# A change to a kernel

A Trainium2 kernel in Tile. Each change is traced through the code before it is run; then its result is given, and at the end why.

## The inputs

From the reference program:

~~~python
kernel_name = 'mk_xattn_ffn_d2_seqx_r4_760c85'
~~~

The reference program's inputs, by name, type and shape:

~~~text
x: float32 [16, 256, 256]
ctx_1024: float32 [16, 256, 256]
L0_xattn_Wq: float32 [256, 256]
L0_xattn_Wkv: float32 [32, 256]
L0_xattn_Wc: float32 [256, 256]
L0_ffn_Wr: float32 [8, 256]
L0_ffn_W1: float32 [8, 256, 1024]
L0_ffn_b1: float32 [8, 1024]
L0_ffn_W2: float32 [8, 1024, 256]
L0_ffn_b2: float32 [8, 256]
L1_xattn_ln_gamma: float32 [256]
L1_xattn_ln_beta: float32 [256]
L1_xattn_w_q: float32 [256, 1024]
L1_xattn_w_kv: float32 [256, 2048]
L1_xattn_w_out: float32 [1024, 256]
L1_xattn_b_out: float32 [256]
L1_xattn_gate: float32 [1]
L1_ffn_Wc: float32 [256, 32, 4]
L1_ffn_bc: float32 [32, 4]
L1_ffn_W1: float32 [32, 4, 256, 32]
L1_ffn_b1: float32 [32, 4, 32]
L1_ffn_W2: float32 [32, 4, 256, 32]
L1_ffn_b2: float32 [32, 4, 256]
~~~

## The kernel

This version passes the check below. Parts that the changes do not touch are left out, as marked.

~~~python
from contextlib import ExitStack
import concourse.bass as bass
import concourse.tile as tile
from concourse import mybir
from concourse.bass import ts
from concourse.masks import make_identity
F32 = mybir.dt.float32
AF = mybir.ActivationFunctionType
ALU = mybir.AluOpType
AX = mybir.AxisListType
PSUM = bass.MemoryType.PSUM
P = 128
B, S, D = 16, 256, 256
NT = B * S // P
DC = D // P
EPS = 1e-5
H = 16
DH0 = 16
DH1 = 64
INNER = H * DH1
KVW = 2 * P + DH0
E0 = 8
HID = 1024
HC = HID // P
TG = 512
NG = B * S // TG
G = 32
NE, SETS, F = 32, 4, 32
ES = NE * SETS
QT = 8
QG = QT * P // G
class Net:
    def __init__(self, ctx, tc, a):
# ... lines 34 to 36 left out
        self.cst = ctx.enter_context(tc.tile_pool(name="cst", bufs=1))
        self.ident = self.cst.tile([P, P], F32, name="ident")
        make_identity(nc, self.ident)
        self.rev = self.cst.tile([P, S], F32, name="rev")
        nc.gpsimd.iota(
            self.rev, pattern=[[-1, S]], base=S, channel_multiplier=0,
            allow_small_or_imprecise_dtypes=True,
        )
        self.eps = self.cst.tile([P, 1], F32, name="eps")
        nc.gpsimd.memset(self.eps, EPS)
        self.x = []
        for b in range(B):
            t = self.cst.tile([P, 2, D], F32, name=f"x_{b}")
            self.x.append(t)
    def xt(self, i):
        return self.x[i // 2][:, i % 2, :]
    def psum_pools(self, ctx, name):
        tc = self.tc
        self.ps_lg = ctx.enter_context(tc.tile_pool(name=f"{name}_lg", bufs=2, space=PSUM))
        self.ps_tr = ctx.enter_context(tc.tile_pool(name=f"{name}_tr", bufs=2, space=PSUM))
        self.ps_mm = ctx.enter_context(tc.tile_pool(name=f"{name}_mm", bufs=2, space=PSUM))
    def evac(self, out, in_, scale=None):
        nc = self.nc
        self.flip ^= 1
        if self.flip:
            if scale is None:
                nc.vector.tensor_copy(out, in_)
            else:
                nc.vector.tensor_scalar(out, in_, scale, None, ALU.mult)
        else:
            nc.scalar.activation(out, in_, AF.Copy, scale=1.0 if scale is None else scale)
    def stats_tiles(self, pool, name):
        mv = pool.tile([P, NT, 2], F32, name=f"{name}_mv")
        rs = pool.tile([P, NT], F32, name=f"{name}_rs")
        return mv, rs
    def stats(self, pool, src, mv, i):
        nc = self.nc
        st = pool.tile([P, 6], F32, tag="bnst", name="bnst", bufs=4)
        nc.vector.bn_stats(st, src)
        nc.vector.bn_aggr(mv[:, i, :], st)
    def rstd(self, mv, rs, i0, i1):
        nc = self.nc
        nc.scalar.activation(rs[:, i0:i1], mv[:, i0:i1, 1], AF.Sqrt, bias=self.eps)
        nc.vector.reciprocal(rs[:, i0:i1], rs[:, i0:i1])
    def normed(self, out, src, mv, rs, i):
        self.nc.vector.tensor_scalar(
            out, src, mv[:, i, 0:1], rs[:, i : i + 1], ALU.subtract, ALU.mult
        )
    def attention(self, work, small, q, k, v, dh, pos, o):
        nc = self.nc
        for lt in range(2):
            for hg in range(H // 4):
                lg = self.ps_lg.tile([P, 4, S], F32, tag="lg", name="lg")
# ... lines 90 to 92 left out
                nmx = small.tile([P, 4], F32, tag="nmx", name="nmx")
                nc.vector.tensor_reduce(nmx, lg, AX.X, ALU.max, negate=True)
                ex = work.tile([P, 4, S], F32, tag="ex", name="ex")
                den = small.tile([P, 4], F32, tag="den", name="den")
# ... lines 97 to 102 left out
                rden = small.tile([P, 4], F32, tag="rden", name="rden")
                nc.vector.reciprocal(rden, den)
                exT = work.tile([P, 2, 4, P], F32, tag="exT", name="exT")
                for mc in range(2):
                    tr = self.ps_tr.tile([P, 4, P], F32, tag="tr", name="tr")
# ... lines 108 to 110 left out
                ov = self.ps_mm.tile([P, 4, dh], F32, tag="mm", name="ov")
# ... lines 112 to 118 left out
                nc.vector.tensor_tensor(
                    o[:, lt, ts(hg, 4), :], ov,
                    rden.unsqueeze(2).to_broadcast([P, 4, dh]), ALU.mult,
                )
    def layer0_attention(self, mv1):
        nc, tc, a = self.nc, self.tc, self.a
        with ExitStack() as ctx:
            self.psum_pools(ctx, "a")
            wp = ctx.enter_context(tc.tile_pool(name="a_w", bufs=1))
            work = ctx.enter_context(tc.tile_pool(name="a_work", bufs=3))
            big = ctx.enter_context(tc.tile_pool(name="a_big", bufs=2))
            small = ctx.enter_context(tc.tile_pool(name="a_small", bufs=6))
# ... lines 131 to 135 left out
            wq = wp.tile([P, DC, D], F32, name="wq")
            nc.gpsimd.dma_start(wq, a["L0_WqT"].rearrange("(c p) e -> p c e", p=P))
            wc = wp.tile([P, DC, D], F32, name="wc")
            nc.gpsimd.dma_start(wc, a["L0_WcT"].rearrange("(c p) e -> p c e", p=P))
            wkv = wp.tile([P, DC, 2 * DH0], F32, name="wkv")
            nc.gpsimd.dma_start(wkv, a["L0_WkvT"].rearrange("(c p) e -> p c e", p=P))
            wkp = wp.tile([P, DC, KVW], F32, name="wkp")
# ... lines 143 to 157 left out
            for b in range(B):
                xb, ctxT = self.x[b], self.ctxT[b]
                xn = work.tile([P, 2, D], F32, tag="xn", name="xn")
                for t in range(2):
                    self.normed(xn[:, t, :], xb[:, t, :], mv, rs, 2 * b + t)
                xnT = work.tile([P, DC, S], F32, tag="xnT", name="xnT")
                tr = self.ps_tr.tile([P, DC, 2, P], F32, tag="tr", name="tr")
# ... lines 165 to 168 left out
                qT = big.tile([P, DC, S], F32, tag="qT", name="qT")
                mm = self.ps_mm.tile([P, DC, S], F32, tag="mm", name="mm")
# ... lines 171 to 177 left out
                kvp = big.tile([P, 2, KVW], F32, tag="kvp", name="kvp")
                for mc in range(2):
                    mm = self.ps_mm.tile([P, KVW], F32, tag="mm", name="mm")
# ... lines 181 to 186 left out
                sc = self.ps_mm.tile([P, 2, S], F32, tag="mm", name="sc")
# ... lines 188 to 193 left out
                best = small.tile([P, 2], F32, tag="best", name="best")
                nc.vector.tensor_reduce(best, sc, AX.X, ALU.max)
                key = work.tile([P, 2, S], F32, tag="key", name="key")
# ... lines 197 to 201 left out
                first = small.tile([P, 2], F32, tag="first", name="first")
                nc.vector.tensor_reduce(first, key, AX.X, ALU.max)
                hot = work.tile([P, 2, S], F32, tag="hot", name="hot")
# ... lines 205 to 208 left out
                hotT = big.tile([P, 2, S], F32, tag="hotT", name="hotT")
                tr = self.ps_tr.tile([P, 2, 2, P], F32, tag="tr", name="tr")
# ... lines 211 to 214 left out
                kT = big.tile([P, 2, S], F32, tag="kT", name="kT")
                mm = self.ps_mm.tile([P, 2, S], F32, tag="mm", name="mm")
# ... lines 217 to 223 left out
                vv = big.tile([P, 2, DH0], F32, tag="vv", name="vv")
                mm = self.ps_mm.tile([P, 2, DH0], F32, tag="mm", name="mm")
# ... lines 226 to 232 left out
                o = big.tile([P, 2, H, DH0], F32, tag="o", name="o")
# ... lines 234 to 241 left out
                oT = big.tile([P, DC, S], F32, tag="oT", name="oT")
                tr = self.ps_tr.tile([P, DC, 2, P], F32, tag="tr", name="tr")
# ... lines 244 to 248 left out
                mm = self.ps_mm.tile([P, 2, D], F32, tag="mm", name="mm")
                for t in range(2):
                    for c in range(DC):
# ... lines 252 to 254 left out
                        )
                nc.vector.tensor_tensor(xb, xb, mm, ALU.add)
                for t in range(2):
                    self.stats(small, xb[:, t, :], mv1, 2 * b + t)
    def layer0_experts(self, mv1, rs1, mv2):
        nc, tc, a = self.nc, self.tc, self.a
        with ExitStack() as ctx:
            ps_h = ctx.enter_context(tc.tile_pool(name="b_psh", bufs=4, space=PSUM))
            ps_y = ctx.enter_context(tc.tile_pool(name="b_psy", bufs=4, space=PSUM))
            keep = ctx.enter_context(tc.tile_pool(name="b_keep", bufs=1))
            wp = ctx.enter_context(tc.tile_pool(name="b_w", bufs=2))
            hp = ctx.enter_context(tc.tile_pool(name="b_h", bufs=2))
            work = ctx.enter_context(tc.tile_pool(name="b_work", bufs=3))
            small = ctx.enter_context(tc.tile_pool(name="b_small", bufs=4))
            wr = keep.tile([P, DC, E0], F32, name="wr")
            nc.gpsimd.dma_start(wr, a["L0_WrT"].rearrange("(c p) e -> p c e", p=P))
            b1 = keep.tile([P, E0, HC], F32, name="b1")
            nc.gpsimd.dma_start(b1, a["L0_b1T"].rearrange("p (e h) -> p e h", h=HC))
            b2 = keep.tile([E0, D], F32, name="b2")
            nc.gpsimd.dma_start(b2, a["L0_b2"])
            self.rstd(mv1, rs1, 0, NT)
            xnT = []
            rl = keep.tile([P, NT, E0], F32, name="rl")
            for g in range(NG):
                xT = keep.tile([P, DC, TG], F32, name=f"xnT_{g}")
                xnT.append(xT)
                trs = []
                for c in range(DC):
                    tr = ps_h.tile([P, TG // P, P], F32, tag="h", name=f"tr{c}")
                    trs.append(tr)
                for t in range(TG // P):
                    i = g * (TG // P) + t
                    xn = work.tile([P, D], F32, tag="xn", name="xn")
                    self.normed(xn, self.xt(i), mv1, rs1, i)
                    for c in range(DC):
                        nc.tensor.transpose(trs[c][:, t, :], xn[:, ts(c, P)], self.ident)
                for c in range(DC):
                    self.evac(xT[:, c, :], trs[c].rearrange("p t l -> p (t l)"))
                lo = ps_y.tile([P, TG // P, E0], F32, tag="y", name="lo")
                for t in range(TG // P):
                    for c in range(DC):
                        nc.tensor.matmul(
                            lo[:, t, :], xT[:, c, ts(t, P)], wr[:, c, :],
                            start=(c == 0), stop=(c == DC - 1),
                        )
                self.evac(rl[:, ts(g, TG // P), :], lo)
            comb = self.top2(keep, small, rl)
            for b in range(B):
                ct = ps_y.tile([P, 2, P], F32, tag="y", name="ct")
                for t in range(2):
                    nc.tensor.matmul(
                        ct[0:E0, t, :], comb[:, 2 * b + t, :], self.ident, start=True, stop=True
                    )
                cT = small.tile([E0, 2, P], F32, tag="cT", name="cT", bufs=2)
                self.evac(cT, ct[0:E0])
                bb = ps_y.tile([P, 2, D], F32, tag="y", name="bb")
                for t in range(2):
                    nc.tensor.matmul(bb[:, t, :], cT[:, t, :], b2, start=True, stop=True)
                nc.vector.tensor_tensor(self.x[b], self.x[b], bb, ALU.add)
            for e in range(E0):
                w1 = wp.tile([P, DC, HID], F32, tag="w1", name="w1")
                nc.sync.dma_start(w1, a["L0_W1"][e].rearrange("(c p) h -> p c h", p=P))
                w2 = wp.tile([P, HC, D], F32, tag="w2", name="w2")
                nc.sync.dma_start(w2, a["L0_W2"][e].rearrange("(c p) d -> p c d", p=P))
                for g in range(NG):
                    hT = hp.tile([P, HC, TG], F32, tag="hT", name="hT")
                    for hc in range(HC):
                        ph = ps_h.tile([P, TG], F32, tag="h", name="ph")
                        for c in range(DC):
                            nc.tensor.matmul(
                                ph, w1[:, c, ts(hc, P)], xnT[g][:, c, :],
                                start=(c == 0), stop=(c == DC - 1),
                            )
                        nc.scalar.activation(
                            hT[:, hc, :], ph, AF.Gelu, bias=b1[:, e, hc : hc + 1]
                        )
                    for t in range(TG // P):
                        i = g * (TG // P) + t
                        py = ps_y.tile([P, D], F32, tag="y", name="py")
                        for hc in range(HC):
                            nc.tensor.matmul(
                                py, hT[:, hc, ts(t, P)], w2[:, hc, :],
                                start=(hc == 0), stop=(hc == HC - 1),
                            )
                        xi = self.xt(i)
                        nc.vector.scalar_tensor_tensor(
                            xi, py, comb[:, i, e : e + 1], xi, ALU.mult, ALU.add
                        )
                        if e == E0 - 1:
                            self.stats(small, xi, mv2, i)
    def top2(self, keep, small, rl):
        nc = self.nc
        shape = [P, NT, E0]
        rev = self.rev[:, 0:E0].unsqueeze(1).to_broadcast(shape)
        def wide(t):
            return t.unsqueeze(2).to_broadcast(shape)
        def tmp(name):
            return keep.tile([P, NT], F32, name=name)
        mx, sm = tmp("r_mx"), tmp("r_sm")
        nc.vector.tensor_reduce(mx, rl, AX.X, ALU.max)
        pr = keep.tile(shape, F32, name="r_pr")
        nc.vector.tensor_tensor(pr, rl, wide(mx), ALU.subtract)
        nc.scalar.activation(pr, pr, AF.Exp)
        nc.vector.tensor_reduce(sm, pr, AX.X, ALU.add)
        nc.vector.reciprocal(sm, sm)
        nc.vector.tensor_tensor(pr, pr, wide(sm), ALU.mult)
        comb = keep.tile(shape, F32, name="r_comb")
        left = keep.tile(shape, F32, name="r_left")
        hit = keep.tile(shape, F32, name="r_hit")
        top, first = tmp("r_top"), tmp("r_first")
        for n in range(2):
            src = pr if n == 0 else left
            nc.vector.tensor_reduce(top, src, AX.X, ALU.max)
            nc.vector.tensor_tensor(hit, src, wide(top), ALU.is_equal)
            nc.vector.tensor_tensor(hit, hit, rev, ALU.mult)
            nc.vector.tensor_reduce(first, hit, AX.X, ALU.max)
            nc.vector.tensor_tensor(hit, hit, wide(first), ALU.is_equal)
            if n == 0:
                nc.vector.scalar_tensor_tensor(left, hit, -2.0, pr, ALU.mult, ALU.add)
                nc.vector.tensor_tensor(comb, hit, pr, ALU.mult)
            else:
                nc.vector.tensor_tensor(hit, hit, pr, ALU.mult)
                nc.vector.tensor_tensor(comb, comb, hit, ALU.add)
        return comb
    def load_layer1_attention(self, pool):
        nc, a = self.nc, self.a
        self.w_q = pool.tile([P, DC, INNER], F32, name="w_q")
        nc.gpsimd.dma_start(self.w_q, a["L1_w_q"].rearrange("(c p) n -> p c n", p=P))
        self.w_kv = pool.tile([P, DC, 2 * INNER], F32, name="w_kv")
        nc.gpsimd.dma_start(self.w_kv, a["L1_w_kv"].rearrange("(c p) n -> p c n", p=P))
        self.w_out = pool.tile([P, INNER // P, D], F32, name="w_out")
        nc.gpsimd.dma_start(self.w_out, a["L1_w_out"].rearrange("(c p) n -> p c n", p=P))
        self.gamma = pool.tile([P, DC], F32, name="gamma")
        nc.gpsimd.dma_start(self.gamma, a["L1_gammaT"])
        self.beta = pool.tile([P, DC], F32, name="beta")
        nc.gpsimd.dma_start(self.beta, a["L1_betaT"])
        self.b_out = pool.tile([P, D], F32, name="b_out")
        nc.gpsimd.dma_start(self.b_out, a["L1_b_out"].partition_broadcast(P))
        self.gate = pool.tile([P, 1], F32, name="gate")
        nc.gpsimd.dma_start(self.gate, a["L1_gate"].partition_broadcast(P))
    def layer1_attention(self, mv2, mv3):
        nc, tc = self.nc, self.tc
        NC = INNER // P
        with ExitStack() as ctx:
            self.psum_pools(ctx, "c")
            keep = ctx.enter_context(tc.tile_pool(name="c_keep", bufs=1))
            work = ctx.enter_context(tc.tile_pool(name="c_work", bufs=2))
            big = ctx.enter_context(tc.tile_pool(name="c_big", bufs=2))
            one = ctx.enter_context(tc.tile_pool(name="c_one", bufs=1))
            small = ctx.enter_context(tc.tile_pool(name="c_small", bufs=6))
            rs2 = keep.tile([P, NT], F32, name="ln2_rs")
            self.rstd(mv2, rs2, 0, NT)
            mvi, rsi = self.stats_tiles(keep, "ln2i")
            for i in range(NT):
                y = work.tile([P, D], F32, tag="y", name="y")
                self.normed(y, self.xt(i), mv2, rs2, i)
                self.stats(small, y, mvi, i)
            self.rstd(mvi, rsi, 0, NT)
            tg = keep.tile([P, 1], F32, name="tg")
            nc.scalar.activation(tg, self.gate, AF.Tanh)
            for b in range(B):
                xb, ctxT = self.x[b], self.ctxT[b]
                kT = big.tile([P, NC, S], F32, tag="kT", name="kT")
                for n in range(0, NC, 2):
                    mm = self.ps_mm.tile([P, 2, S], F32, tag="mm", name="mm")
# ... lines 420 to 426 left out
                vv = big.tile([P, 2, INNER], F32, tag="vv", name="vv")
                for mc in range(2):
                    for n in range(2):
                        mm = self.ps_mm.tile([P, 512], F32, tag="mm", name="mm")
                        for c in range(DC):
# ... lines 432 to 435 left out
                            )
                        self.evac(vv[:, mc, ts(n, 512)], mm)
                xn = work.tile([P, 2, D], F32, tag="xn", name="xn")
                for t in range(2):
                    i = 2 * b + t
                    self.normed(xn[:, t, :], xb[:, t, :], mv2, rs2, i)
                    self.normed(xn[:, t, :], xn[:, t, :], mvi, rsi, i)
                xnT = work.tile([P, DC, S], F32, tag="xnT", name="xnT")
                tr = self.ps_tr.tile([P, DC, 2, P], F32, tag="tr", name="tr")
# ... lines 445 to 452 left out
                qT = big.tile([P, NC, S], F32, tag="qT", name="qT")
                for n in range(0, NC, 2):
                    mm = self.ps_mm.tile([P, 2, S], F32, tag="mm", name="mm")
# ... lines 456 to 462 left out
                o = one.tile([P, 2, H, DH1], F32, tag="o", name="o")
# ... lines 464 to 471 left out
                oT = one.tile([P, NC, S], F32, tag="oT", name="oT")
                for n in range(0, NC, 2):
                    tr = self.ps_tr.tile([P, 2, 2, P], F32, tag="tr", name="tr")
# ... lines 475 to 479 left out
                mm = self.ps_mm.tile([P, 2, D], F32, tag="mm", name="mm")
# ... lines 481 to 486 left out
                up = work.tile([P, 2, D], F32, tag="up", name="up")
# ... lines 488 to 493 left out
    def layer1_experts(self, mv3, out):
        nc, tc, a = self.nc, self.tc, self.a
        NGR = NT * P // G
        with ExitStack() as ctx:
            self.psum_pools(ctx, "d")
            keep = ctx.enter_context(tc.tile_pool(name="d_keep", bufs=1))
            wc = keep.tile([P, DC, ES], F32, name="wc")
            nc.sync.dma_start(wc, a["L1_Wc"].rearrange("(c p) n -> p c n", p=P))
            bc = keep.tile([ES, 1], F32, name="bc")
            nc.sync.dma_start(bc, a["L1_bc"])
            tie = keep.tile([ES, G], F32, name="tie")
            nc.sync.dma_start(tie, a["tie"].partition_broadcast(ES))
            b1 = keep.tile([P, NE], F32, name="b1")
            nc.sync.dma_start(b1, a["L1_b1T"])
            b2 = keep.tile([ES, D], F32, name="b2")
            nc.sync.dma_start(b2, a["L1_b2"])
            w2 = keep.tile([P, NE, D], F32, name="w2")
            permT = keep.tile([ES, NT * P], F32, name="permT")
            inner = keep.tile([P, NE, NGR], F32, name="inner")
            rs3 = keep.tile([P, NT], F32, name="ln3_rs")
            self.rstd(mv3, rs3, 0, NT)
            with ExitStack() as part:
                self.pick(part, wc, bc, tie, b1, w2, permT, inner, mv3, rs3)
            with ExitStack() as part:
                self.put_back(part, b2, w2, permT, inner, out)
    def pick(self, ctx, wc, bc, tie, b1, w2, permT, inner, mv3, rs3):
        nc, tc, a = self.nc, self.tc, self.a
        one = ctx.enter_context(tc.tile_pool(name="d_one", bufs=1))
        work = ctx.enter_context(tc.tile_pool(name="d_work", bufs=2))
        small = ctx.enter_context(tc.tile_pool(name="d_small", bufs=4))
        w1 = one.tile([P, DC, ES, F], F32, name="w1")
# ... lines 525 to 531 left out
        HT = TG // P
        wide = [ES, TG // G, G]
        for q in range(NT // QT):
            pk = one.tile([P, DC, ES, QG], F32, tag="pk", name="pk")
            for half in range(QT // HT):
                i0 = q * QT + half * HT
                xn = work.tile([P, HT, D], F32, tag="xn", name="xn")
                for t in range(HT):
                    self.normed(xn[:, t, :], self.xt(i0 + t), mv3, rs3, i0 + t)
                xT = work.tile([P, DC, TG], F32, tag="xT", name="xT")
                for c in range(DC):
                    tr = self.ps_tr.tile([P, HT, P], F32, tag="tr", name="tr")
# ... lines 544 to 546 left out
                mm = self.ps_mm.tile([ES, TG], F32, tag="mm", name="mm")
# ... lines 548 to 551 left out
                lo = work.tile(wide, F32, tag="lo", name="lo")
# ... lines 553 to 556 left out
                mx = small.tile([ES, TG // G], F32, tag="mx", name="mx")
# ... lines 558 to 563 left out
                perm = work.tile([P, HT, ES], F32, tag="perm", name="perm")
                tr = self.ps_tr.tile([P, HT, ES], F32, tag="tr", name="tr")
# ... lines 566 to 568 left out
                for t in range(HT):
                    for g0 in range(0, P // G, 2):
                        lg = self.ps_lg.tile([P, 2, 512], F32, tag="lg", name="lg")
# ... lines 572 to 584 left out
            for eh in range(2):
                mm = self.ps_mm.tile([P, NE // 2, QG], F32, tag="mm", name="mm")
# ... lines 587 to 601 left out
    def put_back(self, ctx, b2, w2, permT, inner, out):
        nc, tc = self.nc, self.tc
        NGR, GT = NT * P // G, P // G
        one = ctx.enter_context(tc.tile_pool(name="e_one", bufs=1))
        work = ctx.enter_context(tc.tile_pool(name="e_work", bufs=3))
        for c in range(DC):
            res = one.tile([P, NGR, ES], F32, tag="res", name="res")
            rv = res.rearrange("p g (e s) -> p s e g", s=SETS)
            EB = 512 // NGR
            for eb in range(NE // EB):
                for s0 in range(0, SETS, 2):
                    lg = self.ps_lg.tile([P, 2, EB, NGR], F32, tag="lg", name="lg")
# ... lines 614 to 622 left out
            for b in range(B):
                acc = self.ps_mm.tile([P, 2, P], F32, tag="mm", name="acc")
                for t in range(2):
                    i = 2 * b + t
                    tr = self.ps_tr.tile([ES, GT, P], F32, tag="tr", name="tr")
                    for g in range(GT):
                        nc.tensor.transpose(tr[:, g, :], res[:, i * GT + g, :], self.ident)
                    rr = work.tile([ES, GT, P], F32, tag="rr", name="rr")
# ... lines 631 to 642 left out
    def run(self, out):
        tc = self.tc
        mv1, rs1 = self.stats_tiles(self.cst, "ln1")
        mv2 = self.cst.tile([P, NT, 2], F32, name="ln2_mv")
        mv3 = self.cst.tile([P, NT, 2], F32, name="ln3_mv")
        with tc.tile_pool(name="ac", bufs=1) as ac:
            self.ctxT = []
            for b in range(B):
                t = ac.tile([P, DC, S], F32, name=f"ctxT_{b}")
                self.ctxT.append(t)
            self.layer0_attention(mv1)
            self.load_layer1_attention(ac)
            self.layer0_experts(mv1, rs1, mv2)
            self.layer1_attention(mv2, mv3)
        self.layer1_experts(mv3, out)
def network(tc, a, out):
    with ExitStack() as ctx:
        Net(ctx, tc, a).run(out)
def _laid_out(i):
    import numpy as np
    i = {k: np.asarray(v) for k, v in i.items()}
# ... lines 664 to 690 left out
def kernel(**inputs):
# ... lines 692 to 696 left out
    for name, v in _laid_out(inputs).items():
        v = np.ascontiguousarray(v)
        arrays[f"in_{name}"] = v
        args[name] = nc.dram_tensor(
            f"in_{name}", v.shape, mybir.dt.from_np(v.dtype), kind="ExternalInput"
        ).ap()
    out = nc.dram_tensor("out_x", (B, S, D), F32, kind="ExternalOutput").ap()
# ... lines 704 to 708 left out
~~~

## The check

Each version is built for the chip and then run in the instruction-level simulator with its race detector on. The run must end, and the outputs must be finite and agree with the reference within bounds. A version can fail by a data race, a semaphore race, a deadlock, NaN or inf, wrong values, a read of memory that it has not written, or a refusal by the build. The simulator fills memory that was never written with NaN and refuses most reads of bytes that still belong to an earlier tile. Tile gives a tile its slot at its first write; tiles of one tag take their slots in the order in which the code first writes them, while other ready work may be reordered; a deadlock over slots is found when the kernel is built.

## Change 1, to the kernel above

~~~diff
--- before.py
+++ after.py
@@ -1,10 +1,11 @@
-from contextlib import ExitStack
+from contextlib import ExitStack, nullcontext
 import concourse.bass as bass
 import concourse.tile as tile
 from concourse import mybir
 from concourse.bass import ts
 from concourse.masks import make_identity
 F32 = mybir.dt.float32
+I32 = mybir.dt.int32
 AF = mybir.ActivationFunctionType
 ALU = mybir.AluOpType
 AX = mybir.AxisListType
@@ -22,8 +23,11 @@
 E0 = 8
 HID = 1024
 HC = HID // P
+TOP = 2
+RT = 256
+REGION = B * S
+NPASS = (TOP * B * S + E0 * (RT - 1)) // RT
 TG = 512
-NG = B * S // TG
 G = 32
 NE, SETS, F = 32, 4, 32
 ES = NE * SETS
@@ -44,6 +48,8 @@
         )
         self.eps = self.cst.tile([P, 1], F32, name="eps")
         nc.gpsimd.memset(self.eps, EPS)
+        self.mhalf = self.cst.tile([P, 2], F32, name="mhalf")
+        nc.gpsimd.memset(self.mhalf, -0.5)
         self.x = []
         for b in range(B):
             t = self.cst.tile([P, 2, D], F32, name=f"x_{b}")
@@ -78,6 +84,11 @@
         nc = self.nc
         nc.scalar.activation(rs[:, i0:i1], mv[:, i0:i1, 1], AF.Sqrt, bias=self.eps)
         nc.vector.reciprocal(rs[:, i0:i1], rs[:, i0:i1])
+    def rstd2(self, mv, rs, i):
+        nc = self.nc
+        r = rs[:, i : i + 2]
+        nc.gpsimd.tensor_scalar(r, mv[:, i : i + 2, 1], EPS, None, ALU.add)
+        nc.gpsimd.tensor_tensor(r, r, self.mhalf, ALU.pow)
     def normed(self, out, src, mv, rs, i):
         self.nc.vector.tensor_scalar(
             out, src, mv[:, i, 0:1], rs[:, i : i + 1], ALU.subtract, ALU.mult
@@ -120,7 +131,7 @@
                     o[:, lt, ts(hg, 4), :], ov,
                     rden.unsqueeze(2).to_broadcast([P, 4, dh]), ALU.mult,
                 )
-    def layer0_attention(self, mv1):
+    def layer0_attention(self, mv1, rs1):
         nc, tc, a = self.nc, self.tc, self.a
         with ExitStack() as ctx:
             self.psum_pools(ctx, "a")
@@ -256,126 +267,246 @@
                 nc.vector.tensor_tensor(xb, xb, mm, ALU.add)
                 for t in range(2):
                     self.stats(small, xb[:, t, :], mv1, 2 * b + t)
-    def layer0_experts(self, mv1, rs1, mv2):
-        nc, tc, a = self.nc, self.tc, self.a
-        with ExitStack() as ctx:
-            ps_h = ctx.enter_context(tc.tile_pool(name="b_psh", bufs=4, space=PSUM))
-            ps_y = ctx.enter_context(tc.tile_pool(name="b_psy", bufs=4, space=PSUM))
-            keep = ctx.enter_context(tc.tile_pool(name="b_keep", bufs=1))
-            wp = ctx.enter_context(tc.tile_pool(name="b_w", bufs=2))
-            hp = ctx.enter_context(tc.tile_pool(name="b_h", bufs=2))
-            work = ctx.enter_context(tc.tile_pool(name="b_work", bufs=3))
-            small = ctx.enter_context(tc.tile_pool(name="b_small", bufs=4))
-            wr = keep.tile([P, DC, E0], F32, name="wr")
-            nc.gpsimd.dma_start(wr, a["L0_WrT"].rearrange("(c p) e -> p c e", p=P))
-            b1 = keep.tile([P, E0, HC], F32, name="b1")
-            nc.gpsimd.dma_start(b1, a["L0_b1T"].rearrange("p (e h) -> p e h", h=HC))
-            b2 = keep.tile([E0, D], F32, name="b2")
-            nc.gpsimd.dma_start(b2, a["L0_b2"])
-            self.rstd(mv1, rs1, 0, NT)
-            xnT = []
-            rl = keep.tile([P, NT, E0], F32, name="rl")
-            for g in range(NG):
-                xT = keep.tile([P, DC, TG], F32, name=f"xnT_{g}")
-                xnT.append(xT)
-                trs = []
-                for c in range(DC):
-                    tr = ps_h.tile([P, TG // P, P], F32, tag="h", name=f"tr{c}")
-                    trs.append(tr)
-                for t in range(TG // P):
-                    i = g * (TG // P) + t
-                    xn = work.tile([P, D], F32, tag="xn", name="xn")
-                    self.normed(xn, self.xt(i), mv1, rs1, i)
-                    for c in range(DC):
-                        nc.tensor.transpose(trs[c][:, t, :], xn[:, ts(c, P)], self.ident)
-                for c in range(DC):
-                    self.evac(xT[:, c, :], trs[c].rearrange("p t l -> p (t l)"))
-                lo = ps_y.tile([P, TG // P, E0], F32, tag="y", name="lo")
-                for t in range(TG // P):
-                    for c in range(DC):
-                        nc.tensor.matmul(
-                            lo[:, t, :], xT[:, c, ts(t, P)], wr[:, c, :],
-                            start=(c == 0), stop=(c == DC - 1),
-                        )
-                self.evac(rl[:, ts(g, TG // P), :], lo)
-            comb = self.top2(keep, small, rl)
-            for b in range(B):
-                ct = ps_y.tile([P, 2, P], F32, tag="y", name="ct")
-                for t in range(2):
-                    nc.tensor.matmul(
-                        ct[0:E0, t, :], comb[:, 2 * b + t, :], self.ident, start=True, stop=True
-                    )
-                cT = small.tile([E0, 2, P], F32, tag="cT", name="cT", bufs=2)
-                self.evac(cT, ct[0:E0])
-                bb = ps_y.tile([P, 2, D], F32, tag="y", name="bb")
-                for t in range(2):
-                    nc.tensor.matmul(bb[:, t, :], cT[:, t, :], b2, start=True, stop=True)
-                nc.vector.tensor_tensor(self.x[b], self.x[b], bb, ALU.add)
-            for e in range(E0):
-                w1 = wp.tile([P, DC, HID], F32, tag="w1", name="w1")
-                nc.sync.dma_start(w1, a["L0_W1"][e].rearrange("(c p) h -> p c h", p=P))
-                w2 = wp.tile([P, HC, D], F32, tag="w2", name="w2")
-                nc.sync.dma_start(w2, a["L0_W2"][e].rearrange("(c p) d -> p c d", p=P))
-                for g in range(NG):
-                    hT = hp.tile([P, HC, TG], F32, tag="hT", name="hT")
-                    for hc in range(HC):
-                        ph = ps_h.tile([P, TG], F32, tag="h", name="ph")
-                        for c in range(DC):
-                            nc.tensor.matmul(
-                                ph, w1[:, c, ts(hc, P)], xnT[g][:, c, :],
-                                start=(c == 0), stop=(c == DC - 1),
-                            )
-                        nc.scalar.activation(
-                            hT[:, hc, :], ph, AF.Gelu, bias=b1[:, e, hc : hc + 1]
-                        )
-                    for t in range(TG // P):
-                        i = g * (TG // P) + t
-                        py = ps_y.tile([P, D], F32, tag="y", name="py")
-                        for hc in range(HC):
-                            nc.tensor.matmul(
-                                py, hT[:, hc, ts(t, P)], w2[:, hc, :],
-                                start=(hc == 0), stop=(hc == HC - 1),
-                            )
-                        xi = self.xt(i)
-                        nc.vector.scalar_tensor_tensor(
-                            xi, py, comb[:, i, e : e + 1], xi, ALU.mult, ALU.add
-                        )
-                        if e == E0 - 1:
-                            self.stats(small, xi, mv2, i)
-    def top2(self, keep, small, rl):
+                self.route(work, small, b, mv1, rs1)
+    def routing_tiles(self, ctx):
+        nc, a = self.nc, self.a
+        keep = ctx.enter_context(self.tc.tile_pool(name="r_keep", bufs=1))
+        dram = ctx.enter_context(
+            self.tc.tile_pool(name="r_dram", bufs=1, space=bass.MemoryType.DRAM)
+        )
+        self.xs = dram.tile([E0 * REGION, D], F32, name="xs")
+        self.ys = dram.tile([E0 * REGION, D], F32, name="ys")
+        self.wr = keep.tile([P, DC, E0], F32, name="wr")
+        nc.gpsimd.dma_start(self.wr, a["L0_WrT"].rearrange("(c p) e -> p c e", p=P))
+        self.b2 = keep.tile([E0, D], F32, name="b2")
+        nc.gpsimd.dma_start(self.b2, a["L0_b2"])
+        self.pos = keep.tile([P, NT, TOP], I32, name="pos")
+        self.gates = keep.tile([P, NT, TOP], F32, name="gates")
+        self.base = keep.tile([P, E0], F32, name="base")
+        nc.gpsimd.memset(self.base, 0.0)
+        self.region = keep.tile([P, E0], F32, name="region")
+        nc.gpsimd.iota(
+            self.region, pattern=[[REGION, E0]], base=0, channel_multiplier=0,
+            allow_small_or_imprecise_dtypes=True,
+        )
+        self.ones = keep.tile([P, P], F32, name="ones")
+        nc.gpsimd.memset(self.ones, 1.0)
+        self.before = keep.tile([P, P], F32, name="before")
+        nc.gpsimd.affine_select(
+            self.before, self.ones, pattern=[[1, P]], compare_op=ALU.is_gt, fill=0.0,
+            base=0, channel_multiplier=-1,
+        )
+    def route(self, work, small, b, mv, rs):
         nc = self.nc
-        shape = [P, NT, E0]
-        rev = self.rev[:, 0:E0].unsqueeze(1).to_broadcast(shape)
+        shape = [P, 2, E0]
+        xb = self.x[b]
+        self.rstd2(mv, rs, 2 * b)
+        xn = work.tile([P, 2, D], F32, tag="rxn", name="rxn")
+        for t in range(2):
+            self.normed(xn[:, t, :], xb[:, t, :], mv, rs, 2 * b + t)
+        xnT = work.tile([P, DC, S], F32, tag="xnT", name="rxnT")
+        tr = self.ps_tr.tile([P, DC, 2, P], F32, tag="tr", name="tr")
+        for c in range(DC):
+            for t in range(2):
+                nc.tensor.transpose(tr[:, c, t, :], xn[:, t, ts(c, P)], self.ident)
+        self.evac(xnT, tr.rearrange("p c t l -> p c (t l)"))
+        lo = self.ps_mm.tile(shape, F32, tag="mm", name="lo")
+        for t in range(2):
+            for c in range(DC):
+                nc.tensor.matmul(
+                    lo[:, t, :], xnT[:, c, ts(t, P)], self.wr[:, c, :],
+                    start=(c == 0), stop=(c == DC - 1),
+                )
         def wide(t):
             return t.unsqueeze(2).to_broadcast(shape)
-        def tmp(name):
-            return keep.tile([P, NT], F32, name=name)
+        def tmp(name, sh=None):
+            return small.tile(sh or [P, 2], F32, tag=name, name=name, bufs=2)
         mx, sm = tmp("r_mx"), tmp("r_sm")
-        nc.vector.tensor_reduce(mx, rl, AX.X, ALU.max)
-        pr = keep.tile(shape, F32, name="r_pr")
-        nc.vector.tensor_tensor(pr, rl, wide(mx), ALU.subtract)
+        nc.vector.tensor_reduce(mx, lo, AX.X, ALU.max)
+        pr = tmp("r_pr", shape)
+        nc.vector.tensor_tensor(pr, lo, wide(mx), ALU.subtract)
         nc.scalar.activation(pr, pr, AF.Exp)
         nc.vector.tensor_reduce(sm, pr, AX.X, ALU.add)
         nc.vector.reciprocal(sm, sm)
         nc.vector.tensor_tensor(pr, pr, wide(sm), ALU.mult)
-        comb = keep.tile(shape, F32, name="r_comb")
-        left = keep.tile(shape, F32, name="r_left")
-        hit = keep.tile(shape, F32, name="r_hit")
-        top, first = tmp("r_top"), tmp("r_first")
-        for n in range(2):
-            src = pr if n == 0 else left
+        rev = self.rev[:, 0:E0].unsqueeze(1).to_broadcast(shape)
+        left, both, comb = tmp("r_left", shape), tmp("r_both", shape), tmp("r_comb", shape)
+        hits = []
+        for k in range(TOP):
+            src = pr if k == 0 else left
+            top = self.gates[:, 2 * b : 2 * b + 2, k]
+            hit, first = tmp(f"r_hit{k}", shape), tmp("r_first")
             nc.vector.tensor_reduce(top, src, AX.X, ALU.max)
             nc.vector.tensor_tensor(hit, src, wide(top), ALU.is_equal)
             nc.vector.tensor_tensor(hit, hit, rev, ALU.mult)
             nc.vector.tensor_reduce(first, hit, AX.X, ALU.max)
             nc.vector.tensor_tensor(hit, hit, wide(first), ALU.is_equal)
-            if n == 0:
+            if k == 0:
                 nc.vector.scalar_tensor_tensor(left, hit, -2.0, pr, ALU.mult, ALU.add)
-                nc.vector.tensor_tensor(comb, hit, pr, ALU.mult)
-            else:
-                nc.vector.tensor_tensor(hit, hit, pr, ALU.mult)
-                nc.vector.tensor_tensor(comb, comb, hit, ALU.add)
-        return comb
+            hits.append(hit)
+        nc.vector.tensor_tensor(both, hits[0], hits[1], ALU.add)
+        pf = self.ps_mm.tile([P, 3, E0], F32, tag="mm", name="pf")
+        nc.tensor.matmul(pf[:, 0, :], self.before, both[:, 0, :], start=True, stop=True)
+        nc.tensor.matmul(pf[:, 1, :], self.before, both[:, 1, :], start=True, stop=False)
+        nc.tensor.matmul(pf[:, 1, :], self.ones, both[:, 0, :], start=False, stop=True)
+        nc.tensor.matmul(pf[:, 2, :], self.ones, both[:, 0, :], start=True, stop=False)
+        nc.tensor.matmul(pf[:, 2, :], self.ones, both[:, 1, :], start=False, stop=True)
+        row = tmp("r_row", shape)
+        at = tmp("r_at", [P, E0])
+        nc.vector.tensor_tensor(at, self.base, self.region, ALU.add)
+        nc.vector.tensor_tensor(
+            row, pf[:, 0:2, :], at.unsqueeze(1).to_broadcast(shape), ALU.add
+        )
+        nc.vector.tensor_tensor(self.base, self.base, pf[:, 2, :], ALU.add)
+        for k in range(TOP):
+            one, ps = tmp("r_one", shape), tmp("r_ps")
+            nc.vector.tensor_tensor(one, hits[k], row, ALU.mult)
+            nc.vector.tensor_reduce(ps, one, AX.X, ALU.add)
+            nc.vector.tensor_copy(self.pos[:, 2 * b : 2 * b + 2, k], ps)
+        for t in range(2):
+            for k in range(TOP):
+                nc.gpsimd.indirect_dma_start(
+                    self.xs,
+                    bass.IndirectOffsetOnAxis(
+                        ap=self.pos[:, 2 * b + t, k : k + 1], axis=0
+                    ),
+                    xn[:, t, :], None,
+                )
+        nc.vector.tensor_tensor(both, both, pr, ALU.mult)
+        ct = self.ps_mm.tile([P, 2, P], F32, tag="mm", name="ct")
+        for t in range(2):
+            nc.tensor.matmul(ct[0:E0, t, :], both[:, t, :], self.ident, start=True, stop=True)
+        cT = small.tile([E0, 2, P], F32, tag="cT", name="cT", bufs=2)
+        self.evac(cT, ct[0:E0])
+        bb = self.ps_mm.tile([P, 2, D], F32, tag="mm", name="bb")
+        for t in range(2):
+            nc.tensor.matmul(bb[:, t, :], cT[:, t, :], self.b2, start=True, stop=True)
+        nc.vector.tensor_tensor(xb, xb, bb, ALU.add)
+    def passes(self, pool):
+        nc = self.nc
+        shape, wide = [P, E0, REGION // RT], [P, NPASS, E0]
+        def tmp(name, sh):
+            return pool.tile(sh, F32, name=name)
+        mul = tmp("q_mul", [P, REGION // RT])
+        nc.gpsimd.iota(
+            mul, pattern=[[RT, REGION // RT]], base=0, channel_multiplier=0,
+            allow_small_or_imprecise_dtypes=True,
+        )
+        num = tmp("q_num", [P, NPASS])
+        nc.gpsimd.iota(
+            num, pattern=[[1, NPASS]], base=0, channel_multiplier=0,
+            allow_small_or_imprecise_dtypes=True,
+        )
+        more = tmp("q_more", shape)
+        nc.vector.tensor_tensor(
+            more, self.base.unsqueeze(2).to_broadcast(shape),
+            mul.unsqueeze(1).to_broadcast(shape), ALU.is_gt,
+        )
+        need, end = tmp("q_need", [P, E0]), tmp("q_end", [P, E0])
+        nc.vector.tensor_reduce(need, more, AX.X, ALU.add)
+        nc.vector.tensor_tensor_scan(end, need, need, 0.0, ALU.add, ALU.bypass)
+        done, skip = tmp("q_done", wide), tmp("q_skip", wide)
+        nc.vector.tensor_tensor(
+            done, end.unsqueeze(1).to_broadcast(wide), num.unsqueeze(2).to_broadcast(wide),
+            ALU.is_le,
+        )
+        nc.vector.tensor_tensor(skip, done, need.unsqueeze(1).to_broadcast(wide), ALU.mult)
+        ex, at, both = tmp("q_ex", [P, NPASS]), tmp("q_at", [P, NPASS]), tmp("q_both", [P, 2, NPASS])
+        nc.vector.tensor_reduce(ex, done, AX.X, ALU.add)
+        nc.vector.tensor_reduce(at, skip, AX.X, ALU.add)
+        nc.vector.tensor_tensor(at, num, at, ALU.subtract)
+        nc.vector.tensor_scalar(both[:, 1, :], ex, float(E0 - 1), None, ALU.min)
+        nc.vector.tensor_scalar(at, at, float(REGION // RT - 1), float(RT), ALU.min, ALU.mult)
+        nc.vector.scalar_tensor_tensor(
+            both[:, 0, :], both[:, 1, :], float(REGION), at, ALU.mult, ALU.add
+        )
+        which = pool.tile([P, 2, NPASS], I32, name="q_which")
+        nc.vector.tensor_copy(which, both)
+        return which
+    def layer0_experts(self, mv2):
+        nc, tc, a = self.nc, self.tc, self.a
+        with ExitStack() as ctx:
+            ps_t = ctx.enter_context(tc.tile_pool(name="b_pst", bufs=2, space=PSUM))
+            ps_h = ctx.enter_context(tc.tile_pool(name="b_psh", bufs=4, space=PSUM))
+            ps_y = ctx.enter_context(tc.tile_pool(name="b_psy", bufs=2, space=PSUM))
+            keep = ctx.enter_context(tc.tile_pool(name="b_keep", bufs=1))
+            wp = ctx.enter_context(tc.tile_pool(name="b_w", bufs=2))
+            work = ctx.enter_context(tc.tile_pool(name="b_work", bufs=2))
+            small = ctx.enter_context(tc.tile_pool(name="b_small", bufs=4))
+            which = self.passes(keep)
+            last = None
+            for n in range(NPASS):
+                with tc.issue_after(last.ins) if last is not None else nullcontext():
+                    r0 = nc.sync.value_load(
+                        which[0:1, 0, n : n + 1], min_val=0, max_val=E0 * REGION - RT
+                    )
+                    e = nc.sync.value_load(
+                        which[0:1, 1, n : n + 1], min_val=0, max_val=E0 - 1
+                    )
+                w1 = wp.tile([P, DC, HID], F32, tag="w1", name="w1")
+                nc.sync.dma_start(
+                    w1, a["L0_W1"][bass.ds(e, 1)].rearrange("o (c p) h -> p (o c) h", p=P)
+                )
+                b1 = wp.tile([P, HC], F32, tag="b1", name="b1")
+                nc.sync.dma_start(
+                    b1, a["L0_b1T"].rearrange("p (e h) -> p e h", h=HC)[:, bass.ds(e, 1), :]
+                    .rearrange("p o h -> p (o h)"),
+                )
+                w2 = wp.tile([P, HC, D], F32, tag="w2", name="w2")
+                nc.sync.dma_start(
+                    w2, a["L0_W2"][bass.ds(e, 1)].rearrange("o (c p) d -> p (o c) d", p=P)
+                )
+                xg = work.tile([P, RT // P, D], F32, tag="xg", name="xg")
+                last = nc.sync.dma_start(
+                    xg, self.xs[bass.ds(r0, RT)].rearrange("(t p) d -> p t d", p=P)
+                )
+                xT = work.tile([P, DC, RT], F32, tag="xT", name="xT")
+                tr = ps_t.tile([P, DC, RT // P, P], F32, tag="t", name="tr")
+                for c in range(DC):
+                    for t in range(RT // P):
+                        nc.tensor.transpose(tr[:, c, t, :], xg[:, t, ts(c, P)], self.ident)
+                self.evac(xT, tr.rearrange("p c t l -> p c (t l)"))
+                hT = work.tile([P, HC, RT], F32, tag="hT", name="hT")
+                for h0 in range(0, HC, 2):
+                    ph = ps_h.tile([P, 2, RT], F32, tag="h", name="ph")
+                    for j in range(2):
+                        for c in range(DC):
+                            nc.tensor.matmul(
+                                ph[:, j, :], w1[:, c, ts(h0 + j, P)], xT[:, c, :],
+                                start=(c == 0), stop=(c == DC - 1),
+                            )
+                    for j in range(2):
+                        nc.scalar.activation(
+                            hT[:, h0 + j, :], ph[:, j, :], AF.Gelu,
+                            bias=b1[:, h0 + j : h0 + j + 1],
+                        )
+                py = ps_y.tile([P, RT // P, D], F32, tag="y", name="py")
+                for t in range(RT // P):
+                    for hc in range(HC):
+                        nc.tensor.matmul(
+                            py[:, t, :], hT[:, hc, ts(t, P)], w2[:, hc, :],
+                            start=(hc == 0), stop=(hc == HC - 1),
+                        )
+                yo = work.tile([P, RT // P, D], F32, tag="yo", name="yo")
+                nc.vector.tensor_copy(yo, py)
+                nc.sync.dma_start(
+                    self.ys[bass.ds(r0, RT)].rearrange("(t p) d -> p t d", p=P), yo
+                )
+    def collect(self, work, small, b, mv2):
+        nc = self.nc
+        for t in range(2):
+            i = 2 * b + t
+            xi = self.xt(i)
+            for k in range(TOP):
+                yg = work.tile([P, D], F32, tag="yg", name="yg", bufs=4)
+                nc.gpsimd.indirect_dma_start(
+                    yg, None, self.ys,
+                    bass.IndirectOffsetOnAxis(ap=self.pos[:, i, k : k + 1], axis=0),
+                )
+                nc.vector.scalar_tensor_tensor(
+                    xi, yg, self.gates[:, i, k : k + 1], xi, ALU.mult, ALU.add
+                )
+            self.stats(small, xi, mv2, i)
     def load_layer1_attention(self, pool):
         nc, a = self.nc, self.a
         self.w_q = pool.tile([P, DC, INNER], F32, name="w_q")
@@ -403,13 +534,7 @@
             one = ctx.enter_context(tc.tile_pool(name="c_one", bufs=1))
             small = ctx.enter_context(tc.tile_pool(name="c_small", bufs=6))
             rs2 = keep.tile([P, NT], F32, name="ln2_rs")
-            self.rstd(mv2, rs2, 0, NT)
             mvi, rsi = self.stats_tiles(keep, "ln2i")
-            for i in range(NT):
-                y = work.tile([P, D], F32, tag="y", name="y")
-                self.normed(y, self.xt(i), mv2, rs2, i)
-                self.stats(small, y, mvi, i)
-            self.rstd(mvi, rsi, 0, NT)
             tg = keep.tile([P, 1], F32, name="tg")
             nc.scalar.activation(tg, self.gate, AF.Tanh)
             for b in range(B):
@@ -435,10 +560,16 @@
                                 start=(c == 0), stop=(c == DC - 1),
                             )
                         self.evac(vv[:, mc, ts(n, 512)], mm)
+                self.collect(work, small, b, mv2)
                 xn = work.tile([P, 2, D], F32, tag="xn", name="xn")
+                self.rstd2(mv2, rs2, 2 * b)
                 for t in range(2):
                     i = 2 * b + t
                     self.normed(xn[:, t, :], xb[:, t, :], mv2, rs2, i)
+                    self.stats(small, xn[:, t, :], mvi, i)
+                self.rstd2(mvi, rsi, 2 * b)
+                for t in range(2):
+                    i = 2 * b + t
                     self.normed(xn[:, t, :], xn[:, t, :], mvi, rsi, i)
                 xnT = work.tile([P, DC, S], F32, tag="xnT", name="xnT")
                 tr = self.ps_tr.tile([P, DC, 2, P], F32, tag="tr", name="tr")
@@ -645,14 +776,15 @@
         mv1, rs1 = self.stats_tiles(self.cst, "ln1")
         mv2 = self.cst.tile([P, NT, 2], F32, name="ln2_mv")
         mv3 = self.cst.tile([P, NT, 2], F32, name="ln3_mv")
-        with tc.tile_pool(name="ac", bufs=1) as ac:
+        with tc.tile_pool(name="ac", bufs=1) as ac, ExitStack() as ctx:
+            self.routing_tiles(ctx)
             self.ctxT = []
             for b in range(B):
                 t = ac.tile([P, DC, S], F32, name=f"ctxT_{b}")
                 self.ctxT.append(t)
-            self.layer0_attention(mv1)
+            self.layer0_attention(mv1, rs1)
             self.load_layer1_attention(ac)
-            self.layer0_experts(mv1, rs1, mv2)
+            self.layer0_experts(mv2)
             self.layer1_attention(mv2, mv3)
         self.layer1_experts(mv3, out)
 def network(tc, a, out):
~~~

### Trace

1. The diff, hunk by hunk.
- Imports and constants: `nullcontext`, `I32`, `TOP = 2`, `RT = 256`, `REGION = 4096`, `NPASS = (8192 + 2040) // 256 = 39`; `NG` is removed.
- `__init__`: new tile `mhalf` [128, 2], memset to -0.5.
- `rstd2`: GpSimd add of `EPS`, then `ALU.pow`, on two columns of `rs`.
- `layer0_attention` takes `rs1` and calls `route` per batch; PSUM tags "tr" and "mm", SBUF tags "rxn", "xnT", "r_*", "cT".
- `routing_tiles`: DRAM tiles `xs`, `ys` [32768, 256]; SBUF `wr`, `b2`, `pos`, `gates`, `base`, `region`, `ones`, `before`.
- `route`, `passes`, new `layer0_experts`, `collect`: scatter into `xs`, a pass table `which`, 39 passes over 256 rows, gather from `ys`.
- `layer1_attention`: statistics move into the batch loop, after `collect`.
- `run`: opens `routing_tiles`, changes two calls.

2. `rstd2`. Operands are all SBUF, so the GpSimd ban on PSUM is kept. `mv[:, 2b:2b+2, 1]` is written by the two `self.stats` calls just before `route`. The two GpSimd instructions use the same partitions per core, and Tile adds the semaphores. Whether GpSimd accepts `ALU.pow` in `tensor_tensor`, the Trainium skill does not say; this stays an open build risk.

3. PSUM groups in `pf` [128, 3, 8], one bank. Does a later `start=True` break an open group? Order: column group 0 start and stop; group 1 start, then accumulate; group 2 start, then accumulate. Each start comes after the earlier group is finished. The Trainium skill page "PSUM — Partial Sum Buffer" states that a first matmul clears the written-bits and leaves the data, so all three groups read back intact. `lo`, `ph` and `py` likewise finish `t` or `j` before the next start.

4. Slots of tag "mm" (bufs=2) in `route`: `mm` is read by the add into `xb`; `lo` is read by `mx` and `pr`; `pf` needs the slot of `mm`, already released; `ct` takes the slot of `lo`; `bb` takes the slot of `pf`, whose readers `row` and `base` do not depend on `bb`. No cycle forms. Tags "r_first", "r_one", "r_ps" have two uses per batch and bufs=2. `comb` is declared and never written, so it takes no slot. Sizes: `tr` is 2·2·128·4 = 2048 bytes, `bb` 2048 bytes, one bank each. Every VectorE instruction has at most one PSUM tensor input.

5. PSUM total in `layer0_experts`: `b_pst` 2 banks, `b_psh` 4 banks (`ph` is 2·256·4 = 2048 bytes), `b_psy` 2 banks. The sum is 8 of 8.

6. SBUF growth. `r_keep` holds about 2.7 KiB per partition (`b2` 1 KiB, `ones` and `before` 512 bytes each, `pos` and `gates` 256 each). In `layer1_attention`, tag "yg" adds 4 KiB and tag "y" frees 2 KiB. Printed tiles there: `cst` about 34 KiB, `ac` 32 + 8 + 16 + 8 + 1 = 65, `big` 2·24 = 48, `one` 16, `work` 2·(4 + 4 + 2 + 2 + 2) + 4 = 32, together about 198 with `r_keep` against about 208 usable. The margin exceeds 5 KiB; left-out lines may hold more tiles, which is not guessed at.

7. Row numbers. `before[p, j]` is 1 where `j - p > 0`, so `pf[:, 0, :]` counts earlier tokens of tile 0 per expert, and `pf[:, 1, :]` adds all of tile 0. `row = pf + base + region`, with `at` formed before `base` is updated. A token picks two different experts, since `left` subtracts 2 at the first hit, so an expert receives at most 4096 rows and stays inside its region. Values stay below 32768, exact in fp32. Indices are unique within a scatter and across scatters. After batch 15, `base[e]` is the count `n_e`, with the eight counts summing to 8192.

8. Who writes `xs`? The only writer is the `indirect_dma_start(self.xs, ..., xn[:, t, :], None)` in `route`. It writes rows `e·4096` to `e·4096 + n_e - 1`. `routing_tiles` memsets `base` and `ones`; no line clears `xs` or `ys`.

9. The pass table, with sample counts `n_0 = 1000`, `n_1 = 1100`. `need[0]` counts multiples of 256 below 1000: 0, 256, 512, 768, so 4; `need[1] = 5`; `end = 4, 9, ...`. Pass 0: `ex = 0`, `at = 0`, `r0 = 0`, rows 0 to 255, all written. Pass 3: `r0 = 768`. Pass 4: `ex = 1`, `at = 0`, `r0 = 4096`. Pass 38: if the sum of `need` is at most 38, `ex = 8` is clamped to 7, and `at = 38 - sum(need)` lands somewhere in region 7, possibly on rows beyond `n_7`, repeating a block. All `r0` stay within `max_val`.

10. Does pass 3 read only written rows? `xg` loads `self.xs[bass.ds(r0, RT)]`, rows 768 to 1023, with no trimming. Rows 1000 to 1023 were never written. This happens for every expert whose count is not a multiple of 256; eight data-dependent counts all being multiples is very unlikely. The read of unwritten DRAM therefore occurs on every schedule, and those rows hold the simulator's NaN fill.

11. Where the NaN goes. Rows 232 to 255 of the block are partitions 104 to 127 of `xg[:, 1, :]`. `nc.tensor.transpose(tr[:, c, t, :], xg[:, t, ts(c, P)], self.ident)` takes them as input; the Trainium skill page "TensorE: Matmul & The Clock Gate" describes a transpose as a matmul in transpose mode. If it only moves data, the NaN sits in columns 232 to 255 of `xT`, passes through the `w1` matmul, `AF.Gelu` into `hT`, then partitions 104 to 127 of `py`, `yo`, and rows 1000 to 1023 of `ys`. `collect` gathers only rows named by `pos`, so the final output could stay finite. The check counts NaN on the way, and `xg`, `xT`, `hT` and `yo` all carry it from the first partly filled pass.

12. Ordering on DRAM. The scatters, the `xg` loads, the `ys` stores and the gathers all name pool tiles, so Tile records their dependencies, as it does for `which` and `value_load`. Scatters of one batch write disjoint rows. `tc.issue_after(last.ins)` only orders the sync queue behind the previous `xg` load, which waits on a slot freed by TensorE transposes; the `ys` store of the earlier pass needs nothing from later passes, so no cycle appears. The register `r0` lives until its store, about two passes at once.

13. Layer 1 order and values. `collect` writes `mv2` columns 2b and 2b+1 before `rstd2(mv2, ...)`; `stats` on `xn` precedes `rstd2(mvi, ...)`; `xn` is normed in place afterwards. In `route`, `xn` is formed before `bb` is added to `xb`, and `both * pr` equals the old `comb`. The arithmetic matches the passing version for written rows.

14. Weighing. A build refusal (`ALU.pow` on GpSimd, the scan with `ALU.bypass`, the unwritten `comb`, registers) would come first but is only possible; no printed line forces it. The load of unwritten rows of `xs` in the last pass of each expert is certain on every schedule. The simulator fills such memory with NaN, so the load most likely completes and the NaN is met in `xg` and the instructions that consume it. The forecast is a failure by NaN on the way, with a report of an unwritten read as the next most likely form.

Verdict before the run: it produces NaN or inf (chance of passing: 17 in 100).

### Result

The version produced NaN or inf.

~~~text
NonfiniteError: xs_97 has 27392 nan elements, 41.796875%
~~~

## Trying a fix

Steps 8 to 10 found it. In `xs_97`, 27392 elements at 41.796875% mean a 65536-element read: `RT` = 256 rows of `D` = 256, with 107 never scattered. Every row that a pass may load needs a finite value before the first scatter.

~~~diff
--- before.py
+++ after.py
@@ -297,4 +297,11 @@
             base=0, channel_multiplier=-1,
         )
+        with self.tc.tile_pool(name="r_zero", bufs=1) as zp:
+            zero = zp.tile([P, 16, D], F32, name="zero")
+            nc.gpsimd.memset(zero, 0.0)
+            for n in range(E0 * REGION // (P * 16)):
+                nc.sync.dma_start(
+                    self.xs[ts(n, P * 16)].rearrange("(p t) d -> p t d", p=P), zero
+                )
     def route(self, work, small, b, mv, rs):
         nc = self.nc
~~~

Sixteen stores of 2048 rows cover all 32768 rows of `xs`, including blocks that surplus passes load. Tile orders the scatters after them. The 16 KiB tile lies in a pool closed before the attention pools open. `ys` keeps unwritten rows, but `collect` names only written ones; a check of the whole gather source would still fail. That and later faults hidden by this one are the main risks. Chance of passing: 80 in 100.

The patched version passed the check.

The run confirms that clearing `xs` first is enough; the patched version was not run on a chip. The patch cures the fault: padding rows now hold zeros. It adds sixteen stores to `xs` that must land before scatters write the same rows. "before the first scatter" is too strict: an unwritten row needs its value only before the load. Clearing each expert's tail after the scatters would also do, provided that the unwritten blocks of region 7 that surplus passes may load are cleared too.

## Why change 1 failed

The rule comes from the code: a load in whole blocks of `RT` rows needs a writer for every row, also those past an expert's count. Before the change no such block existed: every expert read the full `xnT` tiles in SBUF. On a chip (not run) the padding rows would hold stale bytes; `collect` skips them, so harm needs a stale NaN or inf to cross rows in `nc.tensor.transpose`.

The trace in hindsight. The forecast was right. Steps 8 and 10 decided it: one writer of `xs`, no clearing, and an untrimmed 256-row load.

Step 14 is false in "the load most likely completes and the NaN is met in `xg`": the message names the source, `xs_97`. The spread that step 11 describes was therefore not reached, and its condition on the transpose stays open.

The build risks that steps 2 and 14 left open did not come about: `ALU.pow` on GpSimd, the `ALU.bypass` scan and the unwritten `comb` were accepted. Step 6 allowed for left-out lines, and the space sufficed. The patched version passed, so the first fault hid no second one that this check finds.

To carry over. Where a change scatters a data-dependent number of rows into a DRAM scratch tile and reads it back in fixed-size blocks, check who writes every row of every block before its load: the tail of each last block, and any whole block that a surplus pass may load. In this run the NaN check named the load's source, although no output gathers those rows.
